# A change to a kernel

A Trainium2 kernel in raw Bass for eight cores. Each change is traced through the code before it is run; then its result is given, and at the end why.

## The inputs

From the reference program:

~~~python
kernel_name = 'mk_recurrent_d1_jaxref_1024_0486b5'
def setup_inputs(seed: int = 0):
    np.random.seed(seed)
    _w = jnp.asarray
    def _L0_attn_setup():
        import jax, jax.numpy as jnp
        import numpy as np
        NUM_HEADS = 16
        USE_MASKING = True
        NEG_INF = -1000000000.0
        key = jax.random.key(seed)
        k1, k2 = jax.random.split(key)
        B, S, D = (2, 2048, 1024)
        x = jax.random.normal(k1, (B, S, D), dtype=jnp.float32)
        qkv_weights = jax.random.normal(k2, (D, 3 * D), dtype=jnp.float32) * (1.0 / np.sqrt(D))
        return {'x': x, 'qkv_weights': qkv_weights}
    _L0_attn_in = _L0_attn_setup()
    def _L0_ffn_setup():
        import jax, jax.numpy as jnp
        import numpy as np
        B, S, IN, OUT = (4, 8192, 1024, 1024)
        EPS = 1e-06
        def _xla_quantized_matmul(x2d, weight_q, weight_scale):
            amax = jnp.max(jnp.abs(x2d), axis=-1, keepdims=True)
            x_scale = jnp.maximum(amax, EPS) / 127.0
            x_q = jnp.clip(jnp.round(x2d / x_scale), -128, 127).astype(jnp.int8)
            acc = jax.lax.dot_general(x_q, weight_q, (((1,), (1,)), ((), ())), preferred_element_type=jnp.int32)
            return acc.astype(jnp.float32) * x_scale * weight_scale[None, :]
        key = jax.random.key(seed)
        k1, k2, k3, k4 = jax.random.split(key, 4)
        x = jax.random.normal(k1, (B, S, IN), dtype=jnp.float32)
        weight_q = jax.random.randint(k2, (OUT, IN), -128, 128, dtype=jnp.int32).astype(jnp.int8)
        weight_scale = jax.random.uniform(k3, (OUT,), dtype=jnp.float32, minval=0.001, maxval=0.01)
        bias = jax.random.normal(k4, (OUT,), dtype=jnp.float32) * 0.01
        return {'x': x, 'weight_q': weight_q, 'weight_scale': weight_scale, 'bias': bias}
    _L0_ffn_in = _L0_ffn_setup()
    _d = {
        "L0_attn_x": _L0_attn_in["x"],
        "L0_attn_qkv_weights": _L0_attn_in["qkv_weights"],
        "L0_ffn_weight_q": _L0_ffn_in["weight_q"],
        "L0_ffn_weight_scale": _L0_ffn_in["weight_scale"],
        "L0_ffn_bias": _L0_ffn_in["bias"],
    }
    _x0 = _d["L0_attn_x"]
    _d["L0_attn_x"] = jax.random.normal(jax.random.fold_in(jax.random.key(seed), 1), (4, 4096, 1024), dtype=_x0.dtype)
    del _x0
    return _d
~~~

## The kernel

This version passes the check below. Parts that the changes do not touch are left out, as marked.

~~~python
import numpy as np
import ml_dtypes
import concourse.bass as bass
import concourse.mybir as mybir
from contextlib import ExitStack
from concourse.bass_utils import run_bass_kernel_spmd
F32 = mybir.dt.float32
BF16 = mybir.dt.bfloat16
I8 = mybir.dt.int8
AF = mybir.ActivationFunctionType
ALU = mybir.AluOpType
AX = mybir.AxisListType
# ... lines 13 to 36 stand in the diff
        self.place = {}
# ... lines 38 to 54 stand in the diff
        return (n - 4) % self.NT
    def residuals(self):
        seq, self.added = [], []
        for e in self.seq:
            seq.append(e)
            if e == self.begun:
                seq.extend((("res", 0), ("res", 1)))
            if e[0] in ("gt", "out"):
                self.added.append(e)
                seq.append(("res", len(self.added) + 1))
        self.seq = [e for e in seq if e[0] != "res" or e[1] < len(self.added)]
# ... lines 66 to 73 stand in the diff
                add(("tr", i + 1))
            add(("kk", i))
            if i + 3 < NT:
                add(("norm", i + 3))
            if i + NX < NT:
                add(("load", i + NX))
            if i >= 1:
                add(("scat", i - 1))
            if i + 4 < NT:
                add(("stats", i + 4))
            for at, kind in ((6, "wv"), (11, "wq"), (16, "w8"), (20, "cst")):
                if i == at:
                    add((kind,))
        add(("scat", NT - 1))
    def fillers(self):
        NT, NC, NU = self.NT, self.NC, len(self.units)
        at = {x: n for n, x in enumerate(self.units)}
# ... lines 91 to 123 stand in the diff
                    continue
                later.remove(item)
                kind, n = item[1]
                if kind == "th":
                    seq.append(("th", n))
                    later.append((now["u"] + 2, ("gate", n)))
                elif kind == "pq":
                    seq.append(item[1])
                    later.append((now["u"] + 2, ("xtq", n)))
                elif kind == "xtq":
                    pass
                elif kind != "gate":
                    seq.append(item[1])
                elif n >= 4:
                    seq.append(("gt", n))
                else:
                    seq.append(("gm", n))
                    gated.add(n)
                    flush()
        def all_later(kinds):
            while any(it[1][0] in kinds for it in later):
                later_upto(min(it[0] for it in later if it[1][0] in kinds))
        def flush():
            while outs and len(gated) == 4:
                seq.append(("out", outs.pop(0)))
        def prepare(n):
            if n + 1 < NT:
                later.append((now["u"] + 1, ("pl", n + 1)))
            if n < NT:
                for ahead, kind in ((1, "pn"), (3, "pm"), (5, "pq")):
                    later.append((now["u"] + ahead, (kind, n)))
        def begin(g):
            groups.remove(g)
            e = g["e"]
            if e[0] == "xt":
# ... lines 159 to 174 stand in the diff
            return 2.0 if e[0] == "xt" else 1.0
        def pace(u):
            most = 0.0
            w = sum(weight(e) for e in open_group)
            r, v = 0.0, u
            for g in groups:
                while v < g["by"] and v < NU:
                    r += room[v]
                    v += 1
                w += g["w"]
                most = max(most, w / max(r, 0.5))
            return most
        def may(g, u):
            if g["e"][0] in ("xt", "f"):
                first = next(h for h in groups if h["e"][0] in ("xt", "f"))
                if first is not g or g["e"][0] == "xt" and any(
                        it[1][0] == "pq" or it[1][0] == "xtq" for it in later):
                    return False
            return g["after"] < u
        def demand(e):
            while e not in have:
                if open_group:
                    step()
# ... lines 198 to 237 stand in the diff
                    break
                credit -= weight(open_group[0])
                step()
        while groups or open_group:
            if not open_group:
                begin(groups[0])
            step()
        all_later(("th", "gate"))
        while pend:
            av(pend.pop(0))
def build_program(S=4096):
    NT = S // 128
    NC = S // TC
# ... lines 251 to 258 stand in the diff
    wq_h = nc.dram_tensor("wq", [D, DL], F32, kind="ExternalInput").ap()
    wk_h = nc.dram_tensor("wk", [D, DL], F32, kind="ExternalInput").ap()
    wv_h = nc.dram_tensor("wv", [D, DL], F32, kind="ExternalInput").ap()
    w8_h = nc.dram_tensor("w8", [D, DL], I8, kind="ExternalInput").ap()
    wsc_h = nc.dram_tensor("wsc", [DL], F32, kind="ExternalInput").ap()
    bia_h = nc.dram_tensor("bia", [DL], F32, kind="ExternalInput").ap()
    idb_h = nc.dram_tensor("idb", [128, 128], BF16, kind="ExternalInput").ap()
    out_h = nc.dram_tensor("out", [S, DL], F32, kind="ExternalOutput").ap()
    stack = ExitStack()
    def sb(name, shape, dt, st=stack):
        return st.enter_context(nc.sbuf_tensor(name, shape, dt))
    def ps(name, shape, dt):
# ... lines 271 to 277 stand in the diff
    Wq = sb("Wq", [128, 8, DL], BF16)
    w8s = sb("w8s", [128, 8, DL], BF16)
    idb = sb("idb_s", [128, 128], BF16)
    nhalf = sb("nhalf", [128, 1], F32)
    mv = sb("mv", [128, NT, 2], F32)
    bnst = sb("bnst", [128, 2, 12], F32)
# ... lines 284 to 299 stand in the diff
    wkst = [w[:].rearrange("p k f -> p (k f)").bitcast(F32).rearrange("p (k f) -> p k f", f=DL)
            for w in (Wq, w8s)]
    eT = [sb(f"eT{i}", [128, 1024], BF16) for i in range(NE)]
    x2 = [sb(f"x2_{i}", [128, D], F32) for i in range(2)]
# ... lines 304 to 319 stand in the diff
    s_cst, s_id, s_st = sem("const_in"), sem("ident_in"), sem("out_at")
# ... lines 321 to 326 stand in the diff
    s_xn = [sem("act_xn"), sem("pool_xnb")]
    s_tr, s_xT, s_k, s_sca = sem("pe_tr"), sem("act_xnT"), sem("pe_k"), sem("dve_scatter")
    s_pn, s_pmx, s_pq1, s_pq = sem("pool_xn"), sem("dve_max"), sem("dve_quant1"), sem("dve_quant")
# ... lines 330 to 346 stand in the diff
    def sync_program(s):
        for e in plan.seq:
            if e[0] == "wk":
                for j in range(4):
                    s.dma_start(out=staged(j), in_=wk_h[256 * j:256 * j + 256, :].rearrange(
                        "(kk p) f -> p kk f", p=128)).then_inc(s_wk[j], 16)
            elif e[0] == "load":
                i = e[1]
# ... lines 355 to 357 left out
            elif e[0] == "pl":
                n, i = e[1], plan.token(e[1])
                if n < 2:
                    s.wait_ge(s_k, NT)
                else:
                    s.wait_ge(s_pq, n - 1)
                s.dma_start(out=x2[n % 2][:], in_=x_h[128 * i:128 * i + 128, :]).then_inc(s_x2[n % 2], 16)
            elif e[0] == "res":
                m = e[1]
                src, n = plan.added[m]
                if m >= 2:
                    s.wait_ge(s_res, m - 1)
                if src == "gt":
                    i = plan.token(n)
# ... lines 372 to 384 stand in the diff
    def pool_program(g):
        g.memset(nhalf[:], -0.5).then_inc(s_half, 1)
        for e in plan.seq:
            if e[0] == "wv":
                g.dma_start(**weights(Wv, wv_h)).then_inc(s_wv, 16)
            elif e[0] == "cast":
                for j in (1, 3):
                    g.wait_ge(s_wk[j], 16)
                    g.tensor_copy(Wk[:, 2 * j:2 * j + 2, :], staged(j)).then_inc(s_wkc[1], 1)
            elif e[0] == "wq":
                for h in (0, 1):
                    g.wait_ge(s_wkc[h], 2)
                g.dma_start(**weights(Wq, wq_h)).then_inc(s_wq, 16)
            elif e[0] == "w8":
                g.dma_start(**weights(w8s, w8_h)).then_inc(s_w8, 16)
            elif e[0] == "stats":
# ... lines 401 to 403 left out
                g.tensor_scalar_add(vpe[:, b:b + 1], mv[:, i, 1:2], EPS_LN).then_inc(s_vpe, 1)
# ... lines 405 to 409 left out
                g.tensor_scalar(nmr[:, i:i + 1], mv[:, i, 0:1], rstd[:, i:i + 1], -1.0,
                                ALU.mult, ALU.mult).then_inc(s_nmr, 1)
            elif e[0] == "norm" and e[1] % 2 == 1:
                i = e[1]
                if i >= 3:
                    g.wait_ge(s_tr, i - 2)
                g.wait_ge(s_nmr, i + 1)
                g.tensor_scalar(xnb[i % 3][:], xst[i % NX][:], rstd[:, i:i + 1], nmr[:, i:i + 1],
                                ALU.mult, ALU.add).then_inc(s_xn[1], 1)
            elif e[0] == "pn":
                n, i = e[1], plan.token(e[1])
# ... lines 421 to 433 stand in the diff
            elif e[0] in ("gt", "out"):
                m = plan.added.index(e)
                if e[0] == "gt":
# ... lines 437 to 444 stand in the diff
                g.tensor_tensor(a, a, r, ALU.add).then_inc(s_res, 1)
    def vector_program(v):
        v.memset(v_aug[:, :, :, 64:65], 2.0).then_inc(s_ones, 1)
        for e in plan.seq:
            if e[0] == "stats":
                i = e[1]
                b = i % 2
                v.wait_ge(s_x[i % NX], 16 * (i // NX + 1))
                for h in (0, 1):
                    v.bn_stats(bnst[:, b, 6 * h:6 * h + 6],
                               xst[i % NX][:, 512 * h:512 * h + 512]).then_inc(s_bn, 1)
                v.wait_ge(s_bn, 2 * i + 2)
# ... lines 457 to 466 stand in the diff
                v.wait_ge(s_pn, n + 1)
                v.reduce_max(amx[:, col], x2[n % 2][:], AX.X, apply_absolute_value=True).then_inc(s_pmx, 1)
                v.wait_ge(s_pmx, 4 * n + 1)
                v.tensor_scalar_max(amx[:, col], amx[:, col], EPS_Q).then_inc(s_pmx, 1)
                v.wait_ge(s_pmx, 4 * n + 2)
                v.tensor_scalar_mul(xsc[:, col], amx[:, col], INV127)
                v.reciprocal(qinv[:, col], amx[:, col]).then_inc(s_pmx, 1)
                v.wait_ge(s_pmx, 4 * n + 3)
                v.tensor_scalar_mul(qinv[:, col], qinv[:, col], 127.0).then_inc(s_pmx, 1)
            elif e[0] == "pq":
                n = e[1]
                v.wait_ge(s_pmx, 4 * n + 4)
                v.tensor_scalar(x2[n % 2][:], x2[n % 2][:], qinv[:, n:n + 1], MAGIC,
                                ALU.mult, ALU.add).then_inc(s_pq1, 1)
                v.wait_ge(s_pq1, n + 1)
                if n >= 1:
                    v.wait_ge(s_bank, plan.bank("xt", n - 1) + 1)
                v.tensor_scalar_sub(xqb[:], x2[n % 2][:], MAGIC).then_inc(s_pq, 1)
# ... lines 485 to 509 stand in the diff
                c, j = i // 4, i % 4
# ... lines 511 to 517 stand in the diff
                v.wait_ge(s_th, n + 1)
                v.scalar_tensor_tensor(gB[:, n, :], th[:], 1.0, z1[:],
# ... lines 520 to 539 stand in the diff
        a.dma_start(out=idb[:], in_=idb_h).then_inc(s_id, 16)
        for e in plan.seq:
            if e[0] == "cast":
                for j in (0, 2):
                    a.wait_ge(s_wk[j], 16)
                    a.activation(Wk[:, 2 * j:2 * j + 2, :], staged(j), AF.Copy).then_inc(s_wkc[0], 1)
            elif e[0] == "cst":
                a.dma_start(out=wscB[:], in_=wsc_h.partition_broadcast(128)).then_inc(s_cst, 16)
                a.dma_start(out=biaB[:], in_=bia_h.partition_broadcast(128)).then_inc(s_cst, 16)
            elif e[0] == "norm" and e[1] % 2 == 0:
                i = e[1]
                if i >= 3:
                    a.wait_ge(s_tr, i - 2)
                a.wait_ge(s_nmr, i + 1)
                a.activation(xnb[i % 3][:], xst[i % NX][:], AF.Identity, bias=nmr[:, i:i + 1],
                             scale=rstd[:, i:i + 1]).then_inc(s_xn[0], 1)
            elif e[0] == "tr":
                i = e[1]
# ... lines 558 to 564 stand in the diff
                a.wait_ge(s_z, i + 1)
# ... lines 566 to 587 stand in the diff
                    t.wait_ge(s_xT, i - 1)
                t.wait_ge(s_xn[i % 2], i // 2 + 1)
                for k in range(8):
                    ins = t.transpose(pv[:, 128 * k:128 * k + 128],
                                      xnb[i % 3][:, 128 * k:128 * k + 128], idb[:])
                ins.then_inc(s_tr, 1)
            elif e[0] == "kk":
# ... lines 595 to 598 left out
                        t.wait_ge(s_wkc[h], 2)
                if i >= 4:
                    t.wait_ge(s_sca, i - 3)
                t.wait_ge(s_xT, i + 1)
                for m in (0, 1):
                    for k in range(8):
                        for h in (0, 1):
# ... lines 606 to 674 stand in the diff
                    t.wait_ge(s_exp, u + 1)
# ... lines 676 to 693 stand in the diff
    with nc.Block() as block:
        @block.sync
        def _(s):
            sync_program(s)
        @block.gpsimd
        def _(g):
            pool_program(g)
# ... lines 701 to 712 left out
def _get_nc(S):
    if S not in _NC_CACHE:
        _NC_CACHE[S] = build_program(S)
    return _NC_CACHE[S]
def kernel(L0_attn_x, L0_attn_qkv_weights, L0_ffn_weight_q, L0_ffn_weight_scale,
           L0_ffn_bias):
    x = np.asarray(L0_attn_x)
    W = np.asarray(L0_attn_qkv_weights)
    w8 = np.asarray(L0_ffn_weight_q)
    wsc = np.asarray(L0_ffn_weight_scale)
    bia = np.asarray(L0_ffn_bias)
    B, S, D_ = x.shape
    assert D_ == D
    ident_b = np.eye(128, dtype=ml_dtypes.bfloat16)
    nc = _get_nc(S)
    in_maps = []
    for c in range(8):
        b, half = c // 2, c % 2
        hs = DL * half
        in_maps.append({
# ... lines 733 to 739 stand in the diff
            "bia": np.ascontiguousarray(bia[hs:hs + DL]),
            "idb": ident_b,
        })
    res = run_bass_kernel_spmd(nc, in_maps, core_ids=list(range(8)))
    out = np.empty((B, S, D), dtype=np.float32)
    for c in range(8):
        b, half = c // 2, c % 2
        out[b][:, DL * half:DL * half + DL] = np.asarray(res.results[c]["out"])
    return out
~~~

## The check

Each version is built for the chip and then run in the instruction-level simulator with its race detector on. The run must end, and the outputs must be finite and agree with the reference within bounds. A version can fail by a data race, a semaphore race, a deadlock, NaN or inf, wrong values, a read of memory that it has not written, or a refusal by the build. The simulator fills memory that was never written with NaN and refuses most reads of bytes that still belong to an earlier tile.

## Change 1, to the kernel above

~~~diff
--- before.py
+++ after.py
@@ -13,24 +13,26 @@
 D = 1024
 DL = 512
 NPAIR = 4
+NH = 8
 TC = 512
 EPS_LN = 1e-5
 EPS_Q = 1e-6
 INV127 = 1.0 / 127.0
 MAGIC = 12582912.0
-NE = 9
+NE = 6
+NQ = 5
 NX = 6
 FFN = (0, 0, 1, 3, 5, 7, 8, 8)
-LAG, HOLD = 3, 4
+LAG, HOLD = 3, 1
 class Plan:
     def __init__(self, NT, NC):
         self.NT, self.NC = NT, NC
         self.seq = []
-        self.units = [(c, P, jb) for c in range(NC) for P in range(NPAIR) for jb in range(4 * c + 4)]
-        self.group = {(c, P): n for n, (c, P) in enumerate((c, P) for c in range(NC) for P in range(NPAIR))}
+        self.units = [(c, h, w) for c in range(NC) for h in range(NH) for w in range(2 * c + 2)]
+        self.group = {(c, h): n for n, (c, h) in enumerate((c, h) for c in range(NC) for h in range(NH))}
         self.ends = {}
-        for u, (c, P, jb) in enumerate(self.units):
-            self.ends[c, P] = u
+        for u, (c, h, w) in enumerate(self.units):
+            self.ends[c, h] = u
         self.first_part()
         self.second_part()
         self.residuals()
@@ -38,17 +40,31 @@
         count = {}
         for e in self.seq:
             kind = e[0]
-            if kind in ("q", "f", "v") and e[-1] < 7:
+            if kind in ("q", "f", "v") and e[-2:] != (1, 7):
                 continue
-            key = e[:-1] if kind in ("q", "f", "v") else e
+            key = e[:-2] if kind in ("q", "f", "v") else e
             for name in (kind,) + (("bank",) if kind in ("q", "f", "v", "xt") else ()) + (
-                    ("gate",) if kind in ("gt", "gm", "out") else ()):
+                    ("gate",) if kind in ("gt", "gm", "out") else ()) + (
+                    ("nth",) if kind in ("q", "f", "v") else ()):
                 self.place[name, key] = count.get(name, 0)
                 count[name] = count.get(name, 0) + 1
+            if kind == "xt":
+                self.place["turned", key] = count.get("nth", 0) % 2
     def at(self, *key):
         return self.place[key[0], key]
     def bank(self, *key):
         return self.place["bank", key]
+    def pieces(self, u):
+        c, h, w = self.units[u]
+        if w < 2 * c:
+            return ((2 * w, 0, 0), (2 * w + 1, 0, 512))
+        if w == 2 * c:
+            return ((4 * c, 0, 0), (4 * c + 3, 384, 128))
+        return ((4 * c + 1, 128, 0), (4 * c + 2, 256, 256))
+    def nth(self, *key):
+        return self.place["nth", key]
+    def turned(self, n):
+        return self.place["turned", ("xt", n)]
     def gate(self, *key):
         return self.place["gate", key]
     def token(self, n):
@@ -66,8 +82,8 @@
     def first_part(self):
         NT, add = self.NT, self.seq.append
         for e in (("load", 0), ("load", 1), ("wk",), ("load", 2), ("load", 3), ("load", 4), ("load", 5),
-                  ("stats", 0), ("stats", 1), ("cast",), ("norm", 0), ("norm", 1), ("stats", 2),
-                  ("stats", 3), ("norm", 2), ("tr", 0)):
+                  ("stats", 0), ("norm", 0), ("cast",), ("stats", 1), ("norm", 1), ("tr", 0), ("stats", 2),
+                  ("stats", 3), ("norm", 2)):
             add(e)
         for i in range(NT):
             if i + 1 < NT:
@@ -91,33 +107,31 @@
         groups = []
         for c in range(NC):
             for f in range(NPAIR):
-                by = at[c, f, 0] - 2
-                if f:
-                    by = min(by, at[c, 0, 4 * c + 3])
-                groups.append({"e": ("q", c, f), "w": 8.0, "by": by, "after": self.ends[c - 1, f] if c else -1})
+                by = min(at[c, 2 * f, 0] - 5, at[c, 0, 2 * c + 1] if f else NU)
+                before = NPAIR * c + f - NQ
+                after = self.ends[before // NPAIR, 2 * (before % NPAIR) + 1] if before >= 0 else -1
+                groups.append({"e": ("q", c, f), "w": 16.0, "by": by, "after": after})
             for j in range(4):
-                groups.append({"e": ("v", 4 * c + j), "w": 8.0, "by": at[c, 0, 4 * c + j], "after": -1})
-        dues = [at[c, 0, 0] + 4 * (4 * c + 4) * (j + 1) // FFN[c] - 4 for c in range(NC) for j in range(FFN[c])]
+                by = at[c, 0, 2 * c + (j in (1, 2))]
+                groups.append({"e": ("v", 4 * c + j), "w": 16.0, "by": by, "after": -1})
+        dues = [at[c, 0, 0] + NH * (2 * c + 2) * (j + 1) // FFN[c] - 4 for c in range(NC) for j in range(FFN[c])]
         for n, by in enumerate(dues):
-            after = self.ends[self.token(n) // 4, NPAIR - 1] + LAG if n >= 4 else -1
+            after = self.ends[self.token(n) // 4, NH - 1] + LAG if n >= 4 else -1
             groups.append({"e": ("xt", n), "w": 2.0, "by": by - 6, "after": -1})
-            groups.append({"e": ("f", n), "w": 8.0, "by": by, "after": after})
+            groups.append({"e": ("f", n), "w": 16.0, "by": by, "after": after})
         groups.sort(key=lambda g: g["by"])
         return groups
     def second_part(self):
         NT, NC, units, seq = self.NT, self.NC, self.units, self.seq
         NU = len(units)
-        room = []
-        for c, P, jb in units:
-            jj = jb - 4 * c
-            room.append((1.0, 0.5, 0.0, 0.0)[jj] if jj > 0 else 1.0)
+        room = [1.0 if w < 2 * c else 0.6 for c, h, w in units]
         groups = self.fillers()
         have = set()
         open_group = []
         later = []
         gated = set()
         outs = []
-        now = {"u": -1, "ffn": -1}
+        now = {"u": -1, "end": -9}
         def later_upto(upto):
             for item in sorted(it for it in later if it[0] <= upto):
                 if item not in later:
@@ -159,16 +173,18 @@
                 all_later(("pl", "pn", "pm", "pq"))
                 open_group.append(e)
             else:
-                open_group.extend(e + (k,) for k in range(8))
+                open_group.extend(e + (half, k) for half in (0, 1) for k in range(8))
         def step():
             e = open_group.pop(0)
-            if e[0] == "f" and e[2] == 7:
+            if e[0] == "f" and e[2:] == (0, 7):
                 all_later(("th", "gate"))
             seq.append(e)
             if e[0] == "xt":
+                now["end"] = now["u"]
                 prepare(e[1] + 1)
-            elif e[-1] == 7:
-                have.add(e[:-1])
+            elif e[-2:] == (1, 7):
+                have.add(e[:-2])
+                now["end"] = now["u"]
                 if e[0] == "f":
                     later.append((now["u"] + 4, ("th", e[1])))
         def weight(e):
@@ -198,40 +214,40 @@
                 else:
                     begin(next(g for g in groups if g["e"] == e))
         def av(u):
-            c, P, jb = units[u]
-            if P == 0:
-                demand(("v", jb))
+            c, h, w = units[u]
+            if h == 0:
+                for jb, o, base in self.pieces(u):
+                    demand(("v", jb))
             seq.append(("av", u))
-            if jb == 4 * c + 3:
-                seq.append(("no", self.group[c, P]))
-                if c == NC - 1:
-                    outs.append(self.group[c, P])
+            if w == 2 * c + 1:
+                for f in range(NPAIR):
+                    demand(("q", c, f))
+                seq.append(("no", self.group[c, h]))
+                if c == NC - 1 and h % 2:
+                    outs.append(h // 2)
                     flush()
         seq.append(("pl", 0))
         self.begun = seq[-1]
         prepare(0)
         pend = []
         credit = 0.0
-        for u in range(0, NU, 2):
-            c, P, jb = units[u]
-            now["u"] = u + 1
-            demand(("q", c, P))
-            for v in (u, u + 1):
-                seq.append(("sc", v))
-                pend.append(v)
-            if not any(units[v][2] == 4 * units[v][0] + 3 for v in pend[:-2]):
-                later_upto(u + 1)
+        for u, (c, h, w) in enumerate(units):
+            now["u"] = u
+            demand(("q", c, h // 2))
+            seq.append(("sc", u))
+            pend.append(u)
+            if not any(units[v][2] == 2 * units[v][0] + 1 for v in pend[:-1]):
+                later_upto(u)
             while len(pend) > LAG and not (units[pend[0]][2] == 0 and len(pend) <= LAG + HOLD):
                 av(pend.pop(0))
-            credit += (room[u] + room[u + 1]) * pace(u)
+            credit += room[u] * pace(u)
             while credit > 0.0:
                 if not open_group:
+                    if now["end"] > u - 2:
+                        break
                     g = next((g for g in groups if may(g, u)), None)
                     if g is None:
                         credit = min(credit, 2.0)
-                        break
-                    if g["e"][0] == "f" and seq[-1] == ("xt", g["e"][1]):
-                        credit = min(credit, 4.0)
                         break
                     begin(g)
                 if credit < weight(open_group[0]):
@@ -251,8 +267,7 @@
     G = S // 64
     plan = Plan(NT, NC)
     units = plan.units
-    NG = len(plan.group)
-    chunk_pair = {n: cp for cp, n in plan.group.items()}
+    chunk_head = {n: ch for ch, n in plan.group.items()}
     nc = bass.Bass("TRN2", target_bir_lowering=False)
     x_h = nc.dram_tensor("x", [S, D], F32, kind="ExternalInput").ap()
     xr_h = nc.dram_tensor("xr", [S, DL], F32, kind="ExternalInput").ap()
@@ -271,7 +286,7 @@
         return stack.enter_context(nc.psum_tensor(name, shape, dt))
     def sem(name):
         return stack.enter_context(nc.semaphore(name))
-    kT = sb("kT", [128, NPAIR, S], BF16)
+    kT = sb("kT", [128, 4 * G, 64], BF16)
     v_aug = sb("v_aug", [128, NT, 8, 65], BF16)
     xnT = sb("xnT", [128, NC, 8, TC], BF16)
     Wv = sb("Wv", [128, 8, DL], BF16)
@@ -284,16 +299,14 @@
     vpe = sb("vpe", [128, 2], F32)
     rstd = sb("rstd", [128, NT], F32)
     nmr = sb("nmr", [128, NT], F32)
-    amx = sb("amx", [128, NT], F32)
-    qinv = sb("qinv", [128, NT], F32)
+    amx, qinv = mv[:, :, 0], mv[:, :, 1]
     xsc = sb("xsc", [128, NT], F32)
-    linv = sb("linv", [128, 2, 4], F32)
+    linv = [sb(f"linv{i}", [128, 4], F32) for i in range(2)]
     wscB = sb("wscB", [128, DL], F32)
     biaB = sb("biaB", [128, DL], F32)
-    qT = sb("qT", [128, NPAIR, TC], BF16)
+    qT = sb("qT", [128, 2, NQ, TC], BF16)
     first = ExitStack()
     Wk = sb("Wk", [128, 8, DL], BF16, first)
-    Wkv = Wk[:].rearrange("p k (q h d) -> p k q h d", q=NPAIR, h=2)
     xst = [sb(f"xst{i}", [128, D], F32, first) for i in range(NX)]
     xnb = [sb(f"xnb{i}", [128, D], BF16, first) for i in range(3)]
     first.close()
@@ -304,16 +317,16 @@
     xqb = sb("xqb", [128, D], BF16)
     xqT = [sb(f"xqT{i}", [128, 8, 128], BF16) for i in range(2)]
     gB = sb("gB", [128, 4, DL], BF16)
+    oS = [sb(f"oS{i}", [128, 4, 65], F32) for i in range(2)]
     z1 = sb("z1", [128, DL], F32)
     th = sb("th", [128, DL], F32)
     xres = [sb(f"xres{i}", [128, 512], F32) for i in range(2)]
     att = [xnT[:, c, :, :].rearrange("p k n -> p (k n)").bitcast(F32).rearrange(
         "p (t n) -> p t n", t=4) for c in range(NC)]
     sT = [ps(f"sT{i}", [128, 1024], F32) for i in range(2)]
-    O = ps("O", [128, 1024], F32)
-    pm = [ps(f"pm{i}", [128, 512], F32) for i in range(2)]
-    Ov = O[:].rearrange("p (h x) -> p h x", h=2)[:, :, 0:260].rearrange(
-        "p h (t e) -> p h t e", e=65)
+    O = ps("O", [128, 2, 512], F32)
+    pm = ps("pm", [128, 2, 512], F32)
+    pmb = pm[:].bitcast(BF16)
     s_wk = [sem(f"wk_in{j}") for j in range(4)]
     s_wv, s_wq, s_w8 = (sem(n) for n in ("wv_in", "wq_in", "w8_in"))
     s_wkc = [sem("act_wk"), sem("pool_wk")]
@@ -321,6 +334,7 @@
     s_x = [sem(f"x_in{i}") for i in range(NX)]
     s_x2 = [sem(f"x2_in{i}") for i in range(2)]
     s_xr = [sem(f"xr_in{i}") for i in range(2)]
+    s_qsw = [sem(f"q_swapped{i}") for i in range(NQ)]
     s_half, s_ones = sem("pool_nhalf"), sem("dve_ones")
     s_bn, s_agg = sem("dve_bnstats"), sem("dve_aggr")
     s_vpe, s_rst, s_nmr = sem("pool_vpe"), sem("pool_rstd"), sem("pool_nmr")
@@ -330,17 +344,17 @@
     s_bank, s_free = sem("pe_bank"), sem("dve_bank")
     s_z, s_th, s_gt1, s_gate = sem("pool_z"), sem("act_tanh"), sem("dve_gate1"), sem("dve_gate")
     s_sc, s_exp, s_msk, s_av = sem("pe_scores"), sem("act_exp"), sem("pool_mask"), sem("pe_av")
-    s_li, s_O, s_res = sem("dve_linv"), sem("dve_O"), sem("pool_out")
+    s_O, s_li, s_att, s_res = sem("dve_O"), sem("dve_linv"), sem("dve_att"), sem("pool_out")
+    s_half1 = sem("pe_half")
     def weights(dst, src):
         return dict(out=dst[:], in_=src.rearrange("(kk p) f -> p kk f", p=128))
     def rows(h, c, P):
         return h[TC * c:TC * c + TC, 128 * P:128 * P + 128].rearrange("(t p) d -> p t d", p=128)
-    def diagonal(u):
-        c, P, jb = units[u]
-        return jb - 4 * c
+    def qplace(c, f):
+        return (NPAIR * c + f) % NQ, (NPAIR * c + f) // NQ
     masked = {}
-    for u in range(len(units)):
-        if diagonal(u) >= 0:
+    for u, (c, h, w) in enumerate(units):
+        if w >= 2 * c:
             masked[u] = len(masked)
     def staged(j):
         return wkst[j // 2][:, 2 * (j % 2):2 * (j % 2) + 2, :]
@@ -372,13 +386,19 @@
                     s.dma_start(out=xres[m % 2][:], in_=xr_h[128 * i:128 * i + 128, :]).then_inc(s_xr[m % 2], 16)
                 else:
                     s.dma_start(out=xres[m % 2][:].rearrange("p (t d) -> p t d", t=4),
-                                in_=rows(xr_h, *chunk_pair[n])).then_inc(s_xr[m % 2], 16)
+                                in_=rows(xr_h, NC - 1, n)).then_inc(s_xr[m % 2], 16)
+            elif e[0] == "q" and e[-2:] == (1, 7):
+                c, f = e[1:3]
+                p, n = qplace(c, f)
+                s.wait_ge(s_free, plan.bank("q", c, f) + 1)
+                for r in (0, 64):
+                    s.dma_start(out=qT[64 - r:128 - r, 1, p, :], in_=qT[r:r + 64, 0, p, :]).then_inc(s_qsw[p], 16)
             elif e[0] == "gt":
                 i = plan.token(e[1])
                 s.wait_ge(s_res, plan.added.index(e) + 1)
                 s.dma_start(out=out_h[128 * i:128 * i + 128, :], in_=att[i // 4][:, i % 4, :]).then_inc(s_st, 16)
             elif e[0] == "out":
-                c, P = chunk_pair[e[1]]
+                c, P = NC - 1, e[1]
                 s.wait_ge(s_res, plan.added.index(e) + 1)
                 s.dma_start(out=rows(out_h, c, P), in_=att[c][:, :, 128 * P:128 * P + 128]).then_inc(s_st, 16)
         s.wait_ge(s_st, 16 * NT)
@@ -421,13 +441,15 @@
                 g.wait_ge(s_x2[n % 2], 16 * (n // 2 + 1))
                 g.tensor_scalar(x2[n % 2][:], x2[n % 2][:], rstd[:, i:i + 1], nmr[:, i:i + 1],
                                 ALU.mult, ALU.add).then_inc(s_pn, 1)
-            elif e[0] == "f" and e[2] == 7:
+            elif e[0] == "f" and e[2:] == (1, 7):
                 g.wait_ge(s_free, plan.bank("f", e[1]) + 1)
                 g.tensor_tensor(z1[:], z1[:], biaB[:], ALU.add).then_inc(s_z, 1)
             elif e[0] == "sc" and e[1] in masked:
                 u = e[1]
-                o = 128 * diagonal(u)
-                dg = eT[u % NE][:].rearrange("p (b n) -> p b n", b=2)[:, :, o:o + 128]
+                (jb, o, base), (jb2, o2, base2) = plan.pieces(u)
+                apart = base2 + o2 - base - o
+                dg = eT[u % NE][:, base + o:base + o + 2 * apart].rearrange(
+                    "p (b n) -> p b n", b=2)[:, :, 0:128]
                 g.wait_ge(s_exp, u + 1)
                 g.affine_select(dg, dg, [[0, 2], [1, 128]], ALU.is_ge, 0.0, base=0,
                                 channel_multiplier=-1).then_inc(s_msk, 1)
@@ -437,8 +459,7 @@
                     i = plan.token(e[1])
                     a, r = att[i // 4][:, i % 4, :], xres[m % 2][:]
                 else:
-                    c, P = chunk_pair[e[1]]
-                    a = att[c][:, :, 128 * P:128 * P + 128]
+                    a = att[NC - 1][:, :, 128 * e[1]:128 * e[1] + 128]
                     r = xres[m % 2][:].rearrange("p (t d) -> p t d", t=4)
                 g.wait_ge(s_xr[m % 2], 16 * (m // 2 + 1))
                 g.wait_ge(s_gate, plan.gate(*e) + 1)
@@ -457,10 +478,9 @@
                 v.bn_aggr(mv[:, i, :], bnst[:, b, :]).then_inc(s_agg, 1)
             elif e[0] == "scat":
                 i = e[1]
-                kd = kT[:, :, :].rearrange("p q (d m) -> p q d m", m=G)
                 v.wait_ge(s_k, i + 1)
-                v.tensor_copy(kd[:, :, :, 2 * i:2 * i + 2], kbank(i).rearrange(
-                    "p (m q d) -> p q d m", m=2, q=NPAIR)).then_inc(s_sca, 1)
+                v.tensor_copy(kT[:, :, 2 * i:2 * i + 2], kbank(i).rearrange(
+                    "p (m a) -> p a m", m=2)).then_inc(s_sca, 1)
             elif e[0] == "pm":
                 n = e[1]
                 col = slice(n, n + 1)
@@ -485,25 +505,28 @@
             elif e[0] == "xt":
                 n, b = e[1], plan.bank(*e)
                 v.wait_ge(s_bank, b + 1)
-                v.tensor_copy(xqT[n % 2][:], pm[b % 2][:].bitcast(BF16).rearrange(
-                    "p (k f) -> p k f", k=8)).then_inc(s_free, 1)
-            elif e[0] == "v" and e[2] == 7:
-                i, b = e[1], plan.bank(*e[:2])
+                v.tensor_copy(xqT[n % 2][:].rearrange("p k (r t) -> p r k t", r=2),
+                              pmb[:, ::-1 if plan.turned(n) else 1, 0:512].rearrange(
+                                  "p r (k t) -> p r k t", k=8)).then_inc(s_free, 1)
+            elif e[0] == "v" and e[-2:] == (1, 7):
+                i, b = e[1], plan.bank(*e[:-2])
                 v.wait_ge(s_bank, b + 1)
-                v.tensor_copy(v_aug[:, i, :, 0:64], pm[b % 2][:].rearrange(
-                    "p (h e) -> p h e", h=8)).then_inc(s_free, 1)
-            elif e[0] == "q" and e[3] == 7:
-                b = plan.bank(*e[:3])
+                v.tensor_copy(v_aug[:, i, :, 0:64].rearrange("p (g h) e -> p g h e", g=2),
+                              pm[:, :, 0:256].rearrange("p g (h e) -> p g h e", h=4)).then_inc(s_free, 1)
+            elif e[0] == "q" and e[-2:] == (1, 7):
+                c, f, b = e[1], e[2], plan.bank(*e[:-2])
                 v.wait_ge(s_bank, b + 1)
-                v.tensor_scalar_mul(qT[:, e[2], :], pm[b % 2][:], 0.125).then_inc(s_free, 1)
-            elif e[0] == "f" and e[2] == 7:
-                n, b = e[1], plan.bank(*e[:2])
+                v.tensor_copy(qT[:, 0, qplace(c, f)[0], :].rearrange("p (g n) -> p g n", g=2),
+                              pm[:, :, 0:256]).then_inc(s_free, 1)
+            elif e[0] == "f" and e[-2:] == (1, 7):
+                n, b = e[1], plan.bank(*e[:-2])
                 v.wait_ge(s_bank, b + 1)
                 if n == 0:
                     v.wait_ge(s_cst, 32)
                 else:
                     v.wait_ge(s_gate, plan.gate("gt" if n > 4 else "gm", n - 1) + 1)
-                v.scalar_tensor_tensor(z1[:], pm[b % 2][:], xsc[:, n:n + 1], wscB[:],
+                v.scalar_tensor_tensor(z1[:].rearrange("p (g n) -> p g n", g=2), pm[:, :, 0:256],
+                                       xsc[:, n:n + 1], wscB[:].rearrange("p (g n) -> p g n", g=2),
                                        ALU.mult, ALU.mult).then_inc(s_free, 1)
             elif e[0] == "gt":
                 n, i = e[1], plan.token(e[1])
@@ -511,7 +534,7 @@
                 v.wait_ge(s_th, n + 1)
                 v.scalar_tensor_tensor(th[:], th[:], 1.0, z1[:], ALU.add, ALU.mult).then_inc(s_gt1, 1)
                 v.wait_ge(s_gt1, n - 3)
-                v.wait_ge(s_O, NPAIR * c + NPAIR)
+                v.wait_ge(s_att, NH * c + NH)
                 v.tensor_tensor(att[c][:, j, :], att[c][:, j, :], th[:], ALU.mult).then_inc(s_gate, 1)
             elif e[0] == "gm":
                 n = e[1]
@@ -520,20 +543,23 @@
                                        ALU.add, ALU.mult).then_inc(s_gate, 1)
             elif e[0] == "no":
                 n = e[1]
-                c, P = chunk_pair[n]
-                v.wait_ge(s_av, plan.ends[c, P] + 1)
-                v.reciprocal(linv[:], Ov[:, :, :, 64]).then_inc(s_li, 1)
+                c, h = chunk_head[n]
+                v.wait_ge(s_av, plan.ends[c, h] + 1)
+                v.reduce_sum(oS[n % 2][:].rearrange("p t e -> p (t e)"),
+                             O[:, :, 0:260].rearrange("p r n -> p n r"), AX.X).then_inc(s_O, 1)
+                v.wait_ge(s_O, n + 1)
+                v.reciprocal(linv[n % 2][:], oS[n % 2][:, :, 64]).then_inc(s_li, 1)
                 v.wait_ge(s_li, n + 1)
-                if P == 0:
+                if h == 0:
                     v.wait_ge(s_bank, 1 + max([plan.bank("q", c, f) for f in range(NPAIR)]
                                               + [plan.bank("v", 4 * c + j) for j in range(4)]))
-                v.tensor_tensor(att[c][:, :, 128 * P:128 * P + 128].rearrange(
-                    "p t (h e) -> p h t e", h=2), Ov[:, :, :, 0:64],
-                    linv[:].unsqueeze(3).to_broadcast([128, 2, 4, 64]), ALU.mult).then_inc(s_O, 1)
+                v.tensor_tensor(att[c][:, :, 64 * h:64 * h + 64], oS[n % 2][:, :, 0:64],
+                                linv[n % 2][:].unsqueeze(2).to_broadcast([128, 4, 64]),
+                                ALU.mult).then_inc(s_att, 1)
             elif e[0] == "out":
-                c, P = chunk_pair[e[1]]
-                a = att[c][:, :, 128 * P:128 * P + 128]
-                v.wait_ge(s_O, e[1] + 1)
+                P = e[1]
+                a = att[NC - 1][:, :, 128 * P:128 * P + 128]
+                v.wait_ge(s_att, NH * (NC - 1) + 2 * P + 2)
                 v.wait_ge(s_gate, plan.gate("gm", 3) + 1)
                 v.tensor_tensor(a, a, gB[:, :, 128 * P:128 * P + 128], ALU.mult).then_inc(s_gate, 1)
     def scalar_program(a):
@@ -558,7 +584,7 @@
                 c, j = i // 4, i % 4
                 a.wait_ge(s_tr, i + 1)
                 a.activation(xnT[:, c, :, 128 * j:128 * j + 128],
-                             pm[i % 2][:].bitcast(BF16).rearrange("p (k f) -> p k f", k=8),
+                             pmb[:, i % 2, :].rearrange("p (k f) -> p k f", k=8),
                              AF.Copy).then_inc(s_xT, 1)
             elif e[0] == "th":
                 i = e[1]
@@ -566,22 +592,36 @@
                 a.activation(th[:], z1[:], AF.Tanh, scale=0.5).then_inc(s_th, 1)
             elif e[0] == "sc":
                 u = e[1]
-                o = 128 * max(0, diagonal(u))
+                (jb, o, base), (jb2, o2, base2) = plan.pieces(u)
+                used = slice(base + o, base2 + 512)
                 a.wait_ge(s_sc, u + 1)
-                a.activation(eT[u % NE][:].rearrange("p (b n) -> p b n", b=2)[:, :, o:512],
-                             sT[u % 2][:].rearrange("p (b n) -> p b n", b=2)[:, :, o:512],
-                             AF.Exp).then_inc(s_exp, 1)
+                a.activation(eT[u % NE][:, used], sT[u % 2][:, used], AF.Exp, scale=0.125).then_inc(s_exp, 1)
     def tensor_program(t):
         def bank_free(b):
-            if b >= 2:
-                t.wait_ge(s_free, b - 1)
+            if b >= 1:
+                t.wait_ge(s_free, b)
             else:
-                t.wait_ge(s_xT, NT - 1 + b)
+                t.wait_ge(s_xT, NT)
+        def group(e, left, right):
+            half, k = e[-2:]
+            b, n = plan.bank(*e[:-2]), plan.nth(*e[:-2])
+            if half == 1 and k == 0:
+                t.wait_ge(s_half1, 2 * n + 2)
+            for r in (0, 1):
+                g = r ^ half ^ n % 2
+                ins = t.matmul(pm[:, g, 0:256], left[64 * r:64 * r + 64],
+                               right[64 * r:64 * r + 64, 256 * g:256 * g + 256],
+                               start=(half == 0 and k == 0), stop=(half == 1 and k == 7),
+                               skip_group_check=True)
+                if half == 0 and k == 7:
+                    ins.then_inc(s_half1, 1)
+            if half == 1 and k == 7:
+                ins.then_inc(s_bank, 1)
         exps = 0
         for e in plan.seq:
             if e[0] == "tr":
                 i = e[1]
-                pv = pm[i % 2][:].bitcast(BF16)
+                pv = pmb[:, i % 2, :]
                 if i == 0:
                     t.wait_ge(s_id, 16)
                 if i >= 2:
@@ -606,69 +646,60 @@
                             ins = t.matmul(
                                 kbank(i)[64 * h:64 * h + 64, 256 * m:256 * m + 256],
                                 xnT[:, c, k, 128 * j + 64 * m:128 * j + 64 * m + 64],
-                                Wkv[:, k, :, h, :], start=(k == 0), stop=(k == 7))
+                                Wk[:, k, 256 * h:256 * h + 256], start=(k == 0), stop=(k == 7))
                 ins.then_inc(s_k, 1)
             elif e[0] == "xt":
-                i, b = e[1], plan.bank(*e)
-                pv = pm[b % 2][:].bitcast(BF16)
+                n, b = e[1], plan.bank(*e)
                 bank_free(b)
-                t.wait_ge(s_pq, i + 1)
+                t.wait_ge(s_pq, n + 1)
                 for k in range(8):
-                    ins = t.transpose(pv[:, 128 * k:128 * k + 128],
-                                      xqb[:, 128 * k:128 * k + 128], idb[:])
+                    for r in (0, 1):
+                        ins = t.transpose(pmb[:, r ^ plan.turned(n), 64 * k:64 * k + 64],
+                                          xqb[64 * r:64 * r + 64, 128 * k:128 * k + 128],
+                                          idb[64 * r:64 * r + 64, 64 * r:64 * r + 64])
                 ins.then_inc(s_bank, 1)
             elif e[0] == "v":
-                i, k = e[1:]
-                b = plan.bank("v", i)
-                if k == 0:
-                    bank_free(b)
+                i, half, k = e[1:]
+                if half == 0 and k == 0:
+                    bank_free(plan.bank("v", i))
                     if i == 0:
                         t.wait_ge(s_wv, 16)
-                ins = t.matmul(pm[b % 2][:], xnT[:, i // 4, k, 128 * (i % 4):128 * (i % 4) + 128],
-                               Wv[:, k, :], start=(k == 0), stop=(k == 7))
-                if k == 7:
-                    ins.then_inc(s_bank, 1)
+                group(e, xnT[:, i // 4, k, 128 * (i % 4):128 * (i % 4) + 128], Wv[:, k, :])
             elif e[0] == "q":
-                c, f, k = e[1:]
-                b = plan.bank("q", c, f)
-                if k == 0:
-                    bank_free(b)
+                c, f, half, k = e[1:]
+                if half == 0 and k == 0:
+                    bank_free(plan.bank("q", c, f))
                     if c == 0 and f == 0:
                         t.wait_ge(s_wq, 16)
-                ins = t.matmul(pm[b % 2][:], Wq[:, k, 128 * f:128 * f + 128], xnT[:, c, k, :],
-                               start=(k == 0), stop=(k == 7))
-                if k == 7:
-                    ins.then_inc(s_bank, 1)
+                group(e, Wq[:, k, 128 * f:128 * f + 128], xnT[:, c, k, :])
             elif e[0] == "f":
-                i, k = e[1:]
-                b = plan.bank("f", i)
-                if k == 0:
-                    if i == 0:
+                n, half, k = e[1:]
+                if half == 0 and k == 0:
+                    if n == 0:
                         t.wait_ge(s_w8, 16)
-                    t.wait_ge(s_free, max(b - 1, plan.bank("xt", i) + 1))
-                ins = t.matmul(pm[b % 2][:], xqT[i % 2][:, k, :], w8s[:, k, :],
-                               start=(k == 0), stop=(k == 7))
-                if k == 7:
-                    ins.then_inc(s_bank, 1)
+                    bank_free(plan.bank("f", n))
+                group(e, xqT[n % 2][:, k, :], w8s[:, k, :])
             elif e[0] == "sc":
                 u = e[1]
-                c, P, jb = units[u]
-                o = 128 * max(0, diagonal(u))
+                c, h, w = units[u]
+                p, n = qplace(c, h // 2)
                 if u == 0:
                     t.wait_ge(s_sca, NT)
                 if u >= 2 and u - 1 > exps:
                     t.wait_ge(s_exp, u - 1)
                     exps = u - 1
-                if jb == 0:
-                    t.wait_ge(s_free, plan.bank("q", c, P) + 1)
-                for h in (0, 1):
-                    ins = t.matmul(sT[u % 2][:, 512 * h + o:512 * h + 512],
-                                   kT[64 * h:64 * h + 64, P, 128 * jb:128 * jb + 128],
-                                   qT[64 * h:64 * h + 64, P, o:512], start=True, stop=True)
+                if w == 0 and h % 2 == 0:
+                    t.wait_ge(s_qsw[p], 32 * n + 32)
+                for jb, o, base in plan.pieces(u):
+                    r = jb % 2
+                    at = 32 * h + 2 * (jb // 2)
+                    ins = t.matmul(sT[u % 2][:, base + o:base + 512],
+                                   kT[64 * r:64 * r + 64, at:at + 2, :].rearrange("p a m -> p (a m)"),
+                                   qT[64 * r:64 * r + 64, int(r != h % 2), p, o:512], start=True, stop=True)
                 ins.then_inc(s_sc, 1)
             elif e[0] == "av":
                 u = e[1]
-                c, P, jb = units[u]
+                c, h, w = units[u]
                 if u in masked:
                     t.wait_ge(s_msk, masked[u] + 1)
                 elif u + 1 > exps:
@@ -676,18 +707,19 @@
                     exps = u + 1
                 if u == 0:
                     t.wait_ge(s_ones, 1)
-                elif jb == 0:
-                    t.wait_ge(s_O, plan.group[c, P])
-                if P == 0:
-                    t.wait_ge(s_free, plan.bank("v", jb) + 1)
-                for h in (0, 1):
-                    for it in range(max(0, diagonal(u)), 4):
-                        ins = t.matmul(
-                            O[:, 512 * h + 65 * it:512 * h + 65 * it + 65],
-                            eT[u % NE][:, 512 * h + 128 * it:512 * h + 128 * it + 128],
-                            v_aug[:, jb, 2 * P + h, :],
-                            start=(jb == 0 and it == 0), stop=(jb == 4 * c + it),
-                            skip_group_check=True)
+                elif w == 0:
+                    t.wait_ge(s_O, plan.group[c, h])
+                if h == 0:
+                    t.wait_ge(s_free, 1 + max(plan.bank("v", jb) for jb, o, base in plan.pieces(u)))
+                for jb, o, base in plan.pieces(u):
+                    for it in range(o // 128, 4):
+                        for r in (0, 1):
+                            ins = t.matmul(
+                                O[:, r, 65 * it:65 * it + 65],
+                                eT[u % NE][64 * r:64 * r + 64, base + 128 * it:base + 128 * it + 128],
+                                v_aug[64 * r:64 * r + 64, jb, h, :],
+                                start=(jb == 0 and it == 0), stop=(jb == 4 * c + min(it, 2)),
+                                skip_group_check=True)
                 ins.then_inc(s_av, 1)
     def kbank(i):
         return sT[i // 2 % 2][:, 512 * (i % 2):512 * (i % 2) + 512]
@@ -733,7 +765,8 @@
             "x": np.ascontiguousarray(x[b]),
             "xr": np.ascontiguousarray(x[b][:, hs:hs + DL]),
             "wq": np.ascontiguousarray(W[:, hs:hs + DL]),
-            "wk": np.ascontiguousarray(W[:, D + hs:D + hs + DL]),
+            "wk": np.ascontiguousarray(W[:, D + hs:D + hs + DL].reshape(D, NH, 16, 2, 2).transpose(
+                0, 3, 1, 2, 4).reshape(D, DL)),
             "wv": np.ascontiguousarray(W[:, 2 * D + hs:2 * D + hs + DL]),
             "w8": np.ascontiguousarray(w8[hs:hs + DL, :].T),
             "wsc": np.ascontiguousarray(wsc[hs:hs + DL]),
~~~

### Trace

1. Hunks in order.
 - Constants: `NE` 9→6, `NQ=5`, `HOLD` 4→1. Units become (chunk, head, window).
 - Plan: `pieces`, `nth`, `turned`; groups of 16 steps (half, k).
 - `first_part` reorders stats, norm, cast, tr. `fillers`, `second_part` and `av` are rescheduled, with new `demand` calls.
 - Memory: `kT` becomes [128,256,64]. `amx`/`qinv` become views of `mv`. `linv` doubles, `qT` is [128,2,5,512], `oS` is new, `O` and `pm` become 3-D.
 - Semaphores: `s_qsw`, `s_att`, `s_half1`.
 - Sync: q-swap DMAs. Pool: mask view. Vector: scatter, evacuations, `reduce_sum` into `oS`. Scalar: one slice per exp, scale 0.125. Tensor: 64-row tiles throughout. Host: `wk` columns permuted.

2. SBUF in bytes per partition.
 - Fixed: 32768 (`kT`) + 33280 (`v_aug`) + 65536 (`xnT`) + 24576 (three weights) + 256 (`idb`) + 256 (`mv`) + 96 + 12 + 384 + 32 + 4096 + 10240 (`qT`) = 171532.
 - Overlay: 12288 (`eT`) + 8192 + 2048 + 4096 + 4096 + 2080 (`oS`) + 4096 + 4096 = 40992.
 - Sum: 212524, against about 212,800. That leaves about 300 bytes. Rounding the small tensors to 32 bytes adds about 116, which still fits. PSUM is 4+2+2 = 8 banks.

3. Are overlay bytes taken too early? `oS` lies over `xst5` and `xnb0`. Its first write follows `s_av`, so it follows all PE `kk` work, hence every norm. The `x2` loads wait `s_k, NT`; the `xres` loads follow `pl 0` on the same queue; exps follow `s_sc`. Ordered.

4. `amx, qinv = mv[:, :, 0], mv[:, :, 1]`: can `pm` overwrite a mean still needed? Pool's norm 31 waits `s_nmr, 32`, so every `nmr` read of `mv` is complete before `pn 0`, and `pm 0` waits `s_pn, 1`. Later code reads `rstd` and `nmr` only.

5. K layout. With d = 4a+2b+e, the host places a column at 256b+32h+2a+e. `kk` puts half b on partitions 64b, and scatter gives kT[64b+t, 32h+2a+e, 2i+m]. Scores for jb=2a+b use `r = jb % 2` and `at = 32 * h + 2 * (jb // 2)`: the same location. For jb=5, h=3: r=1, at=100, d=10,11, a=2, b=1, giving 96+4=100. Agrees.

6. Q slots. Head h sits at partitions 64(h%2) in copy 0 and in the other half in copy 1; `int(r != h % 2)` selects correctly. Swap DMAs wait `s_free` for that group; scores wait `s_qsw[p]` at 32n+32, both DMAs' full increments.
 - Reuse: pair m=5 (c=1, f=1) has before=0 and after=ends[0,1], so its PE group follows those scores. The forced demand at c, f=3 has before=4c-2, from the previous chunk, already scored. The vector write waits `s_bank`, behind them in PE order. Safe.

7. Pieces for c=0. w=0: jb 0 at 0..512, jb 3 at 512..640. w=1: jb 1 at 128..512, jb 2 at 512..768. Exp slices 0..640 and 128..768 cover exactly written columns. Mask: apart=512 selects 0..128 and 512..640; apart=384 selects 128..256 and 512..640, inside 896 ≤ 1024. Each pair has opposite row parity and its two pieces lie in different banks. Later reuse of that `sT` waits `s_exp, u-1`, so a row tile moving bank between units is covered.

8. `eT` ring. After each unit `pend` holds at most LAG+HOLD=4, so at sc(u) every av up to u-5 has been issued. exp(u) overwrites eT of u-6 after `s_sc`, and PE matmuls complete in program order, as the Trainium skill's TensorE page states. The mask of u-6 was awaited by that av. Closed.

9. `O` and the row tiles. Row tile r writes bank r always. `start` at jb 0, it 0 clears each bank once; other columns then overwrite on first touch. it=3 receives jb 0, 3, 1, 2 for c=0; `stop` at 4c+min(it,2) matches. Next head's w=0 waits `s_O, n`, raised by the reduce reading both banks.
 - Is `oS[n % 2]` reused safely? Between multiply n-2 and reduce n lie the waits on `s_O` and `s_li` of n-1 on the same FIFO, so the old reader is finished. The read-after-writes have explicit waits.

10. `pm` groups. Group n half 0 maps row r to bank r^n%2; half 1 swaps after `s_half1, 2n+2`, two increments per group. Group n+1 half 0 has the mapping of half 1 of n. For `xt`, turned = completed groups mod 2, also that mapping. So two row tiles never meet in one bank, which the PSUM page says would collide. Each bank gets both K halves; only half 0, k 0 starts. Values are complete.
 - First group waits `s_xT, NT`; later ones wait `s_free, b`, covering the `xt` copy for `f`.

11. `xt` evacuation: out [128,64] per k and r, bank r^turned, read by `::-1 if plan.turned(n) else 1`. Reversed order restores r. Is a negative slice accepted? The Trainium skill does not say for such a slice, though the vector page lists step -1 as a valid step; the builder's handling is unseen. Each operand has three free dims and one PSUM input.

12. Counts: `s_att` reaches 8c+h+1; `gt` waits 8c+8, `out` waits 56+2P+2, raised by head 2P+1. `s_st`: 28 gt + 4 out = 32 = NT. `att[c]` overwrites `xnT[c]` only after the maximum `s_bank` over q and v of c; `av` demands both before `no`.

13. Deadlock? All engines walk one `seq`, so it is enough that each wait targets an earlier event, or earlier work at the same event. Swap DMAs stand at q's last step, before the demanded scores. `gt` on sync needs Pool and vector work at the same event; f's `after` is ends+LAG, by when the last av of that chunk has been issued (at u=E+3 a held start plus E both pop). `res m` follows addition m-2. `first_part` puts stats before its norm, and norm 0 before tr 0. No backward dependence.

14. Weighing. Layout, ring depths, bank rotation and semaphore counts all agree. The riskiest new access is alternating row tiles over the two `pm` banks, closed by `t.wait_ge(s_half1, 2 * n + 2)` with `g = r ^ half ^ n % 2`. Residual doubt lies in the narrow SBUF margin and the reversed slice. The forecast is a pass.

Verdict before the run: it passes the check (chance of passing: 82 in 100).

### Result

The version passed the check. It also gave the right result on a Trainium2 chip.

## Why change 1 passed

A near version failed with a data race:

~~~text
RaceCondition: Single-core race (core 0)
READ(qT) without proper synchronization with prior op WRITE(qT) which is DVE instruction #131, but this READ is only synchronized with DVE instructions through #130. The current op is SDMA packets on HWDGE queue of SP (qSPDynamicHW) engines 0,1,2,3,4,5,6,7,8,9,10,11,12,13,14,15 (#42 on engine 0).
Prior Instruction I-1357 : DVE TensorCopy out=[dt.bfloat16@qT_set+512:[[5120, 128], [1, 512]]] in=[dt.float32@pm_set:[[1024, 128], [512, 2], [1, 256]]]  update:S[dve_bank]++1
[cut]
~~~

From that version to this one (the hunks that bear on the fault; 12 others are left out):

~~~diff
--- before.py
+++ after.py
@@ -48,7 +48,7 @@
                     ("nth",) if kind in ("q", "f", "v") else ()):
                 self.place[name, key] = count.get(name, 0)
+                count[name] = count.get(name, 0) + 1
             if kind == "xt":
                 self.place["turned", key] = count.get("nth", 0) % 2
-                count[name] = count.get(name, 0) + 1
     def at(self, *key):
         return self.place[key[0], key]
~~~

The near version broke the numbering of the shared `pm` turns, which feeds every `s_free` and `s_bank` threshold. In this version `count[name] = count.get(name, 0) + 1` runs for every name, directly after `self.place[name, key] = count.get(name, 0)`. So `q(0,0)` is bank 0 and `q(0,1)` is bank 1, and the swap DMA's `s.wait_ge(s_free, plan.bank("q", c, f) + 1)` needs 2 for `q(0,1)`.

In the near version that increment stood under `if kind == "xt":`, so `q`, `v` and `f` events never advanced it. The second `q` kept bank 0 and its swap waited only for 1, which `q(0,0)`'s copy already gives.

The message fits. `qT_set+512` is slot 1 of copy 0, the slot of `q(0,1)`. Vector issues 1 memset, 96 stats instructions and 32 scatters, 129 in all. Counted from one, #130 is `q(0,0)`'s copy and #131 `q(0,1)`'s: ordered through #130, one short. That the pair is `q(0,1)` is likely, not printed.

The rule comes from the code and the message: a semaphore threshold that is to order a read must cover the very write that is read. The wait line itself is the same in both versions.

The trace in hindsight. The forecast was right. Step 6 comes nearest: "Swap DMAs wait `s_free` for that group". It never tested the numbering that makes the threshold belong to that group, so the deciding line went unexamined. Step 10 closes the row-tile rotation soundly.

Step 13, "a held start plus E both pop", is false beyond chunk 0. For c=1 the start is E-3 and pops at E+1; at E+3 only E pops. Its conclusion, that the last `av` is issued by then, stands. Step 1's "64-row tiles throughout" is also too wide: the `tr` transposes and the `kk` matmuls still take all 128 partitions of their operands.

The space sum (212524) and the `s_st` total (32) recount correctly. The run settles step 2's narrow margin and step 11's reversed slice, where the builder's handling was an open guess.

To carry over. When semaphore thresholds come from a generated numbering, run its counter over the first two events of each kind that share it, and check that the second threshold rises.
